# A change to a kernel

A Trainium2 kernel in raw Bass. Each change is traced through the code before it is run; then its result is given, and at the end why.

## The inputs

From the reference program:

~~~python
kernel_name = 'mk_prb_d1_jaxref_r8_040e68'
_drawn_inputs = setup_inputs
def setup_inputs(seed: int=0):
    np.random.seed(seed)
    _w = jnp.asarray
    def _L0_attn_setup():
        import jax, jax.numpy as jnp
        import numpy as np
        from jax import lax
        B, L, H = (2, 128, 256)
        E, N, TR, K = (512, 16, 128, 4)
        key = jax.random.key(seed)
        ks = jax.random.split(key, 10)
        s = lambda d: 1.0 / np.sqrt(d)
        return {'input_states': jax.random.normal(ks[0], (B, L, H), jnp.float32), 'W_in': jax.random.normal(ks[1], (H, 2 * E), jnp.float32) * s(H), 'conv_kernel': jax.random.normal(ks[2], (E, 1, K), jnp.float32) * s(K), 'conv_bias': jax.random.normal(ks[3], (E,), jnp.float32) * 0.01, 'W_x': jax.random.normal(ks[4], (E, TR + 2 * N), jnp.float32) * s(E), 'W_dt': jax.random.normal(ks[5], (TR, E), jnp.float32) * s(TR), 'b_dt': jax.random.normal(ks[6], (E,), jnp.float32) * 0.01, 'W_out': jax.random.normal(ks[7], (E, H), jnp.float32) * s(E), 'A_log': jax.random.uniform(ks[8], (E, N), jnp.float32, 0.0, 2.0), 'D': jax.random.normal(ks[9], (E,), jnp.float32)}
    _L0_attn_in = _L0_attn_setup()
    def _L0_ffn_setup():
        import jax, jax.numpy as jnp
        import numpy as np
        B, S, H, E, K, I = (2, 128, 256, 32, 8, 96)
        key = jax.random.key(seed)
        ks = jax.random.split(key, 5)
        scaled = lambda k, shp, fan: jax.random.normal(k, shp, jnp.float32) * fan ** (-0.5)
        return {'hidden_states': jax.random.normal(ks[0], (B, S, H), jnp.float32), 'router_w': scaled(ks[1], (E, H), H), 'w_gate': scaled(ks[2], (E, H, I), H), 'w_up': scaled(ks[3], (E, H, I), H), 'w_down': scaled(ks[4], (E, I, H), I)}
    _L0_ffn_in = _L0_ffn_setup()
    _d = {'L0_attn_input_states': _L0_attn_in['input_states'], 'L0_attn_W_in': _L0_attn_in['W_in'], 'L0_attn_conv_kernel': _L0_attn_in['conv_kernel'], 'L0_attn_conv_bias': _L0_attn_in['conv_bias'], 'L0_attn_W_x': _L0_attn_in['W_x'], 'L0_attn_W_dt': _L0_attn_in['W_dt'], 'L0_attn_b_dt': _L0_attn_in['b_dt'], 'L0_attn_W_out': _L0_attn_in['W_out'], 'L0_attn_A_log': _L0_attn_in['A_log'], 'L0_attn_D': _L0_attn_in['D'], 'L0_ffn_router_w': _L0_ffn_in['router_w'], 'L0_ffn_w_gate': _L0_ffn_in['w_gate'], 'L0_ffn_w_up': _L0_ffn_in['w_up'], 'L0_ffn_w_down': _L0_ffn_in['w_down']}
    _x0 = _d['L0_attn_input_states']
    _d['L0_attn_input_states'] = jax.random.normal(jax.random.fold_in(jax.random.key(seed), 1), (16, 256, 256), dtype=_x0.dtype)
    del _x0
    return _d
def setup_inputs(seed=0):
    import zlib
    import numpy as np
    out = dict(_drawn_inputs(seed))
    spreads = {}
    factors = {'L0_attn_conv_bias': 8.0, 'L0_attn_b_dt': 22.201}
    for name, (base, spread) in spreads.items():
        noise = np.random.default_rng([zlib.crc32(name.encode()), seed]).standard_normal(out[name].shape)
        drawn = base * np.exp(spread * noise) if base else spread * noise
        out[name] = jnp.asarray(drawn.astype(out[name].dtype))
    for name, factor in factors.items():
        out[name] = (out[name] * factor).astype(out[name].dtype)
    return out
~~~

## The kernel

This version passes the check below. Parts that the changes do not touch are left out, as marked.

~~~python
from contextlib import ExitStack
import concourse.bass as bass
from concourse import mybir
F32 = mybir.dt.float32
F32R = mybir.dt.float32r
ALU = mybir.AluOpType
ACT = mybir.ActivationFunctionType
AX_X = mybir.AxisListType.X
P = 128
def build(nc, x_d, w_in_d, conv_k_d, conv_b_d, w_x_d, w_dt_d, b_dt_d, w_out_d, a_log_d, d_d,
          router_d, w_gate_d, w_up_d, w_down_d, out_d):
    BLOCKS, T, H = x_d.shape
    E, NS = a_log_d.shape
    TAPS = conv_k_d.shape[2]
    R = w_dt_d.shape[0]
    X, _, U = w_gate_d.shape
    TT, HT, ET = T // P, H // P, E // P
    UT = X * U // P
    PAIRS = UT // 2
    TOPK = 8
    assert (TT, HT, ET, R, NS) == (2, 2, 4, P, 16) and BLOCKS % 2 == 0 and UT == 24
    HALVES = [2, 2, 1, 0, 2, 2, 2, 2, 2, 1, 1, 1, 2, 1, 1, 2]
    AHEAD, EARLY = 4, 2
    assert HALVES[0] == 2 and len(HALVES) == NS and sum(HALVES) == 2 * PAIRS
    def halves(s):
        return range(sum(HALVES[:s]), sum(HALVES[:s + 1]))
    PAIR_AT = [s for p in range(PAIRS) for s in range(NS) if 2 * p + 1 in halves(s)]
    def pairs_at(s, first):
        return [p for p in [PAIR_AT.index(s) + (EARLY if first else 0)] if p < PAIRS] if s in PAIR_AT else []
    FRONT = ["xnT", "hid0", "hid1", "logits", "weightsT", "low", "dt0", "dt1", "C"]
    STEP = {"xnT": 1, "hid0": 2, "hid1": 3, "logits": 4, "weightsT": 8, "low": 9, "dt0": 10, "dt1": 11, "C": 12}
    TAP_STEP = (5, 6)
    GATE_STEP = (13, 14)
    BY_SCALAR = [name for name in FRONT if name not in ("xnT", "logits")]
    NF, NA = len(FRONT), len(BY_SCALAR)
    BCH = 2
    CHUNKS = NS // BCH
    RING = 3
    WGROUPS = 4
    def pieces(p):
        found = []
        for t in range(2):
            at = (2 * p + t) * P
            for e in range(at // U, (at + P - 1) // U + 1):
                found.append((t, max(e * U - at, 0), min((e + 1) * U - at, P), e))
        return found
    assert all(len(pieces(p)) == 4 for p in range(PAIRS)) and PAIRS % RING == 0
    with ExitStack() as ctx:
        def sb(name, shape, dtype=F32):
            return ctx.enter_context(nc.sbuf_tensor(name, shape, dtype))
        def pb(name, shape):
            return ctx.enter_context(nc.psum_tensor(name, shape, F32))
        def sem(name):
            return ctx.enter_context(nc.semaphore(name))
        w_gate = [sb(f"w_gate_{x}", [P, HT, UT * P], F32R) for x in ("hi", "lo")]
        w_up = [sb(f"w_up_{x}", [P, HT, UT * P], F32R) for x in ("hi", "lo")]
        w_in = [sb(f"w_in_{x}", [P, HT, 2 * E], F32R) for x in ("hi", "lo")]
        router = [sb(f"router_{x}", [P, HT, X], F32R) for x in ("hi", "lo")]
        w_x = sb("w_x", [P, ET, R + 2 * NS])
        w_dt = sb("w_dt", [P, E])
        w_out = sb("w_out", [P, ET, H])
        ident = sb("ident", [P, P])
        neg_a = sb("neg_a", [P, ET, NS])
        conv_k = sb("conv_k", [P, ET, TAPS])
        conv_b = sb("conv_b", [P, ET])
        b_dt = sb("b_dt", [P, ET])
        d_quarter = sb("d_quarter", [P, ET])
        x_in = sb("x_in", [P, TT, H])
        stats = sb("stats", [P, TT, 6])
        moments = sb("moments", [P, TT, 2])
        var_eps = sb("var_eps", [P, TT])
        minus_half = sb("minus_half", [P, TT])
        eps = sb("eps", [P, TT])
# ... lines 74 to 87 left out
        PAD = TAPS - 1
# ... lines 89 to 96 left out
        b_rep = sb("b_rep", [P, 2, BCH, T])
        rw_rep = sb("rw_rep", [P, RING, 2, T])
        w_down = sb("w_down", [P, RING, 2, H])
        decay = sb("decay", [P, 2, ET, T])
        state = sb("state", [P, 2, ET, T])
        acc = sb("acc", [P, TT, E])
        moe = sb("moe", [P, RING, 2, T])
        res = sb("res", [P, TT, H])
        staging = [x.rearrange("p a b -> p (a b)") for x in (dt[:, 1, :, :], du2[:, 1, :, :], gate2[:, :, :], w_out[:, :, :])]
# ... lines 106 to 110 left out
        rw_dram = nc.dram_tensor("rw_dram", [2, X, T], F32).ap()
        b_dram = nc.dram_tensor("b_dram", [2, NS, T], F32).ap()
# ... lines 113 to 145 left out
        gate_read = sem("gate_read")
        conv_step = sem("conv_step")
        conv_tanh = sem("conv_tanh")
        u2_ready = sem("u2_ready")
        z_ready = sem("z_ready")
        soft_step = sem("soft_step")
        dt_ready = sem("dt_ready")
        du_ready = sem("du_ready")
        b_loaded = [sem(f"b_loaded{c}") for c in range(2)]
        rw_loaded = [sem(f"rw_loaded{m}") for m in range(RING)]
        w_down_loaded = [sem(f"w_down_loaded{m}") for m in range(RING)]
        decay_ready = sem("decay_ready")
        b_ready = sem("b_ready")
        scanned = sem("scanned")
        turned = sem("turned")
        added = sem("added")
        pair_filled = sem("pair_filled")
        pair_tanh = sem("pair_tanh")
        pair_mul = sem("pair_mul")
        pair_ready = sem("pair_ready")
        pair_used = sem("pair_used")
        y_turned = sem("y_turned")
        y_step = sem("y_step")
        y_ready = sem("y_ready")
        out_filled = sem("out_filled")
        res_loaded = sem("res_loaded")
        res_ready = sem("res_ready")
        stored = sem("stored")
        def wait_alone(eng, signal, value):
            if not isinstance(value, int):
                eng.wait_ge(started, 1)
            eng.wait_ge(signal, value)
        splits = [(w_in[0][:, k, :], w_in[1][:, k, :], w_in_d[k * P:(k + 1) * P, :]) for k in range(HT)]
        es, us = X // WGROUPS, X // WGROUPS * U
        for g in range(WGROUPS):
            for dst, src in ((w_gate, w_gate_d), (w_up, w_up_d)):
                for k in range(HT):
                    splits.append((dst[0][:, k, g * us:(g + 1) * us], dst[1][:, k, g * us:(g + 1) * us],
                                   src[g * es:(g + 1) * es, k * P:(k + 1) * P, :].rearrange("e p i -> p e i")))
        PER_STEP = [2, 0, 2, 0, 2, 0, 2, 2, 2, 2] + [0] * (NS - 10)
        IN_MAIN = [4]
        assert sum(PER_STEP) + sum(IN_MAIN) == len(splits)
        SPLIT_AT = [range(sum(PER_STEP[:s]), sum(PER_STEP[:s + 1])) for s in range(NS)]
        MAIN_SPLIT_AT = [range(sum(PER_STEP) + sum(IN_MAIN[:s]), sum(PER_STEP) + sum(IN_MAIN[:s + 1])) for s in range(NS)]
        EARLY_PAIR_STEP = (8, 10)
        def staged_part(k):
            return staging[k % len(staging)][:, 0:splits[k][0].shape[1]]
        def split_lo(eng, k):
            hi, lo, _ = splits[k]
            eng.wait_ge(split_hi, k + 1)
            eng.tensor_tensor(lo, staged_part(k), hi.bitcast(F32), ALU.subtract).then_inc(split[k % 2], 1)
        def wait_split(eng, count):
            for by in split:
                eng.wait_ge(by, count // 2)
        def first_pair(i, p=0):
            return isinstance(i, int) and i == 0 and p == 0
        def filled(i, name):
            return i * NF + FRONT.index(name) + 1
        def read_a(i, name):
            return i * NA + BY_SCALAR.index(name) + 1
        def blocks(eng, body):
            body(0, 0, True, False)
            with eng.Fori(0, (BLOCKS - 2) // 2) as g:
                body(2 * g + 1, 1, False, False)
                body(2 * g + 2, 0, False, False)
            body(BLOCKS - 1, 1, False, True)
        block = ctx.enter_context(nc.Block())
        @block.sync
        def _(sp):
            def tokens(dram, i):
                one = dram[i, :, :] if isinstance(i, int) else dram[bass.ds(i, 1), :, :].rearrange("o t h -> (o t) h")
                return one.rearrange("(c p) h -> p c h", p=P)
            def load_x(i):
                sp.dma_start(x_in[:, :, :], tokens(x_d, i)).then_inc(x_loaded, 16)
            def load_rw(q, p):
                for t, lo, hi, e in pieces(p):
                    sp.dma_start(rw_rep[lo:hi, p % RING, t, :], rw_dram[q, e:e + 1, :].broadcast_to([hi - lo, T])).then_inc(rw_loaded[p % RING], 16)
            def load_down(p, tiles=(0, 1)):
                for t in tiles:
                    rows = w_down_d.rearrange("e i h -> (e i) h")[(2 * p + t) * P:(2 * p + t + 1) * P, :]
                    sp.dma_start(w_down[:, p % RING, t, :], rows).then_inc(w_down_loaded[p % RING], 16)
            load_x(0)
            sp.dma_start(router_rows, router_d).then_inc(w_small_loaded, 16)
            sp.dma_start(neg_a[:, :, :], a_log_d.rearrange("(c p) n -> p c n", p=P)).then_inc(w_small_loaded, 16)
            sp.dma_start(conv_k[:, :, :], conv_k_d.rearrange("(c p) o k -> p c (o k)", p=P)).then_inc(w_small_loaded, 16)
            for dst, src in ((conv_b, conv_b_d), (b_dt, b_dt_d), (d_quarter, d_d)):
                sp.dma_start(dst[:, :], src.rearrange("(c p) -> p c", p=P), allow_slow_non_contiguous=True).then_inc(w_small_loaded, 16)
            for k, (hi, lo, src) in enumerate(splits):
                m = k % len(staging)
                if k >= len(staging):
                    sp.wait_ge(split[k % 2], (k - len(staging)) // 2 + 1)
                dst = staged_part(k)
                if len(src.shape) == 3:
                    dst = dst.rearrange("p (e i) -> p e i", e=es)
                sp.dma_start(dst, src).then_inc(staged[m], 16)
                if k == 13:
                    sp.wait_ge(front_filled, 1)
                    load_x(1)
                    sp.wait_ge(rw_stored, 16)
                    for p in range(2):
                        load_rw(0, p)
                    for p in range(RING):
                        load_down(p)
                if k == 1:
                    sp.dma_start(w_x[:, :, :], w_x_d.rearrange("(k p) e -> p k e", p=P)).then_inc(w_front_loaded, 16)
                    sp.dma_start(w_dt[:, :], w_dt_d).then_inc(w_front_loaded, 16)
            wait_split(sp, len(splits))
            sp.dma_start(w_out[:, :, :], w_out_d.rearrange("(k p) h -> p k h", p=P)).then_inc(w_late_loaded, 16)
            def store(i):
                wait_alone(sp, res_ready, i + 1)
                sp.dma_start(tokens(out_d, i), res[:, :, :]).then_inc(stored, 16)
            def residual(i, first):
                if not first:
                    wait_alone(sp, stored, i * 16)
                sp.dma_start(res[:, :, :], tokens(x_d, i)).then_inc(res_loaded, 16)
            def main(i, q, first, last, ahead):
                for p in range(PAIRS):
                    if p + 2 < PAIRS or not last:
                        if not (first and p == 0):
                            sp.wait_ge(pair_ready, i * PAIRS + p)
                        load_rw(q if p + 2 < PAIRS else 1 - q, (p + 2) % PAIRS)
                    if p == 1 and ahead:
                        sp.wait_ge(front_filled, filled(i + 1, "xnT"))
                        load_x(i + 2)
                    if p == 3 and not first:
                        store(i - 1)
                    if p == 5:
                        residual(i, first)
                    if (p + 2 < PAIRS or not last) and not (first and p == 0):
                        sp.wait_ge(pair_used, i * PAIRS + p)
                        load_down((p + 2) % PAIRS, (0,))
                        if p == 9 and not last:
                            sp.wait_ge(rw_stored, (i + 2) * 16)
                        load_down((p + 2) % PAIRS, (1,))
            main(0, 0, True, False, True)
            with sp.Fori(0, (BLOCKS - 2) // 2 - 1) as g:
                main(2 * g + 1, 1, False, False, True)
                main(2 * g + 2, 0, False, False, True)
            main(BLOCKS - 3, 1, False, False, True)
            main(BLOCKS - 2, 0, False, False, False)
            main(BLOCKS - 1, 1, False, True, False)
            store(BLOCKS - 1)
            sp.wait_ge(stored, BLOCKS * 16)
            sp.wait_ge(rw_stored, BLOCKS * 16)
            sp.wait_ge(b_stored, BLOCKS * 16)
        @block.gpsimd
        def _(pool):
            pool.memset(minus_half[:, :], -0.5).then_inc(started, 1)
            pool.memset(eps[:, :], 1e-5).then_inc(started, 1)
            pool.memset(ident[:, :], 0.0).then_inc(zeroed, 1)
            pool.memset(hp[:, :, :, 0:PAD], 0.0).then_inc(zeroed, 1)
            pool.wait_ge(zeroed, 1)
            pool.affine_select(out=ident[:, :], in_=ident[:, :], compare_op=ALU.not_equal, fill=1.0, base=0,
                               pattern=[[-1, P]], channel_multiplier=1).then_inc(ident_ready, 1)
            def norm(i):
                pool.wait_ge(started, 2)
                pool.wait_ge(moments_ready, i + 1)
                pool.tensor_tensor(var_eps[:, :], moments[:, :, 1], eps[:, :], ALU.add).then_inc(var_ready, 1)
                pool.wait_ge(var_ready, i + 1)
                pool.tensor_tensor(rstd[:, :], var_eps[:, :], minus_half[:, :], ALU.pow).then_inc(rstd_ready, 1)
            def step_input(i, q):
                pool.wait_ge(dt_ready, i + 1)
                pool.tensor_tensor(du2[:, q, :, :], u2[:, q, :, :], dt[:, q, :, :], ALU.mult).then_inc(du_ready, 1)
            def state_input(i, q, n, m):
                if n == 0:
                    pool.wait_ge(du_ready, i + 1)
                if n % BCH == 0:
                    c = n // BCH
                    pool.wait_ge(b_loaded[c % 2], (i * (CHUNKS // 2) + c // 2 + 1) * 16)
                if not (isinstance(i, int) and i == 0 and n < 2):
                    pool.wait_ge(turned, i * NS + n - 1)
                pool.tensor_tensor(state[:, m, :, :], du2[:, q, :, :],
                                   b_rep[:, n // BCH % 2, n % BCH, :][:, None, :].broadcast_to([P, ET, T]), ALU.mult).then_inc(b_ready, 1)
            def weigh(i, p):
                pool.wait_ge(rw_loaded[p % RING], (i * (PAIRS // RING) + p // RING + 1) * 4 * 16)
                pool.wait_ge(pair_mul, i * PAIRS + p + 1)
                pool.tensor_tensor(moe[:, p % RING, :, :], moe[:, p % RING, :, :], rw_rep[:, p % RING, :, :], ALU.mult).then_inc(pair_ready, 1)
            def tap_1(i, q):
                pool.wait_ge(z_ready, i + 1)
                pool.tensor_tensor(conv[:, q, :, :], conv[:, q, :, :], tmp[:, q, :, :], ALU.add).then_inc(conv_step, 1)
            def gated(i, q):
                pool.wait_ge(y_ready, 2 * i + 1)
                pool.tensor_tensor(u2[:, q, :, :], u2[:, q, :, :], gate2[:, :, :], ALU.mult).then_inc(y_ready, 1)
            norm(0)
            for k in range(1, sum(PER_STEP), 2):
                split_lo(pool, k)
                if k == 3:
                    tap_1(0, 0)
            for p in range(2):
                weigh(0, p)
            step_input(0, 0)
            pool.memset(decay[:, :, :, 0:1], 0.0).then_inc(zeroed, 1)
            state_input(0, 0, 0, 0)
            def main(i, q, first, last):
                for s in range(NS):
                    if s == 1:
                        if not first:
                            weigh(i, 0)
                            gated(i - 1, 1 - q)
                    if s < NS - 1:
                        state_input(i, q, s + 1, (s + 1) % 2)
                    elif not last:
                        state_input(i + 1, 1 - q, 0, 0)
                    if not last and s == 0:
                        norm(i + 1)
                    if first:
                        for k in MAIN_SPLIT_AT[s][1::2]:
                            split_lo(pool, k)
                    for p in pairs_at(s - 1, first):
                        if (s > 1 or first) and p < PAIRS - 1:
                            weigh(i, p)
                    if s == 0 and not first:
                        weigh(i - 1, PAIRS - 1)
                    if not last and s == 4:
                        tap_1(i + 1, 1 - q)
                    if not last and s == 14:
                        step_input(i + 1, 1 - q)
            blocks(pool, main)
            weigh(BLOCKS - 1, PAIRS - 1)
            gated(BLOCKS - 1, 1)
        @block.scalar
        def _(act):
            act.wait_ge(w_small_loaded, 6 * 16)
            act.activation(neg_a[:, :, :], neg_a[:, :, :], ACT.Exp).then_inc(a_exp, 1)
            act.wait_ge(router_turned, 1)
            act.activation(router[0][:, :, :], front_ps[:, 0, 0:HT * X].rearrange("p (k e) -> p k e", k=HT), ACT.Copy).then_inc(router_hi, 1)
            def load_b(q, c):
                src = b_dram[q, c * BCH:(c + 1) * BCH, :]
                act.dma_start(b_rep[:, c % 2, :, :], src[None, :, :].broadcast_to([P, BCH, T])).then_inc(b_loaded[c % 2], 16)
            def decays(i, q, n, m):
                if n == 0:
                    act.wait_ge(dt_ready, i + 1)
                if not (isinstance(i, int) and i == 0 and n < 2):
                    act.wait_ge(scanned, i * NS + n - 1)
                for e in range(ET):
                    last = act.activation(decay[:, m, e, 1:T], dt[:, q, e, 1:T], ACT.Exp, scale=neg_a[:, e, n:n + 1])
                last.then_inc(decay_ready, 1)
            def pair(i, p):
                act.wait_ge(pair_filled, i * PAIRS + p + 1)
                if not (isinstance(i, int) and i == 0 and p < RING):
                    act.wait_ge(pair_used, i * PAIRS + p - RING + 1)
                act.activation(moe[:, p % RING, :, :], pair_ps[:, p % 2, 0, :, :], ACT.Tanh, scale=0.5).then_inc(pair_tanh, 1)
            def front(name, i, q):
                act.wait_ge(front_filled, filled(i, name))
                if name == "xnT":
                    act.activation(xnT[0][:, q, :, :], front_ps[:, :, :], ACT.Copy).then_inc(xnT_hi, 1)
                elif name in ("hid0", "hid1"):
                    e = 2 * (name == "hid1")
                    if first_pair(i) and name == "hid0":
                        act.wait_ge(zeroed, 2)
                    act.activation(hp[:, q, e:e + 2, PAD:], front_ps[:, :, :], ACT.Copy).then_inc(front_read_a, 1)
                elif name == "weightsT":
                    act.activation(rwT, front_ps[0:X, 0, :], ACT.Copy).then_inc(front_read_a, 1)
                    act.wait_ge(front_read_a, read_a(i, name))
                    act.dma_start(rw_dram[q, :, :], rwT).then_inc(rw_stored, 16)
                elif name == "low":
                    act.wait_ge(rw_stored, (i + 1) * 16)
                    act.activation(low[:, :], front_ps[:, 0, :], ACT.Copy, scale=0.5)
                    if not first_pair(i):
                        act.wait_ge(b_stored, i * 16)
                    act.activation(bcT[:, :], front_ps[0:2 * NS, 1, :], ACT.Copy, scale=0.5).then_inc(front_read_a, 1)
                    act.wait_ge(front_read_a, read_a(i, name))
                    act.dma_start(b_dram[q, :, :], bcT[0:NS, :]).then_inc(b_stored, 16)
                elif name == "C":
                    act.activation(c_tok[:, q, :, :], front_ps[:, 0, 0:TT * 2 * NS].rearrange("p (t n) -> p t n", t=TT),
                                   ACT.Copy, scale=0.25).then_inc(front_read_a, 1)
                elif name in ("dt0", "dt1"):
                    e = 2 * (name == "dt1")
                    for j in range(2):
                        last = act.activation(conv[:, q, e + j, :], front_ps[:, j, :], ACT.Identity, bias=b_dt[:, e + j:e + j + 1])
                    last.then_inc(front_read_a, 1)
            def gate(i, half):
                act.wait_ge(gate_filled, 2 * i + half + 1)
                if half == 0 and not first_pair(i):
                    act.wait_ge(y_ready, 2 * i)
                act.activation(gate2[:, 2 * half:2 * half + 2, :], front_ps[:, :, :], ACT.Tanh, scale=0.5).then_inc(gate_tanh, 1)
            def router_exp(i):
                act.wait_ge(lmax_ready, i * 2 + 2)
                act.activation(expl[:, :, :], logit[:, :, :], ACT.Exp).then_inc(expl_ready, 1)
            def conv_first(i, q):
                act.wait_ge(front_read_a, read_a(i, "hid1"))
                for e in range(ET):
                    act.activation(tmp[:, q, e, :], hp[:, q, e, 1:1 + T], ACT.Copy, scale=conv_k[:, e, 1:2])
                for e in range(ET):
                    last = act.activation(conv[:, q, e, :], hp[:, q, e, 0:T], ACT.Identity, bias=conv_b[:, e:e + 1], scale=conv_k[:, e, 0:1])
                last.then_inc(z_ready, 1)
            def conv_silu(i, q):
                act.wait_ge(conv_step, i * 3 + 3)
                act.activation(tmp[:, q, :, :], conv[:, q, :, :], ACT.Tanh, scale=0.5).then_inc(conv_tanh, 1)
            def minus_abs_exp(i, q):
                act.wait_ge(front_read_a, read_a(i, "dt1"))
                act.activation(tmp[:, q, :, :], conv[:, q, :, :], ACT.Abs).then_inc(soft_step, 1)
                act.wait_ge(soft_step, 3 * i + 1)
                act.activation(tmp[:, q, :, :], tmp[:, q, :, :], ACT.Exp, scale=-1.0).then_inc(soft_step, 1)
            def softplus(i, q):
                act.wait_ge(soft_step, 3 * i + 2)
                act.activation(tmp[:, q, :, :], tmp[:, q, :, :], ACT.Ln, bias=1.0).then_inc(soft_step, 1)
            def split_part_hi(k):
                act.wait_ge(staged[k % len(staging)], (k // len(staging) + 1) * 16)
                act.activation(splits[k][0], staged_part(k), ACT.Copy).then_inc(split_hi, 1)
            def first_state(i, q):
                if not (isinstance(i, int) and i == 0):
                    act.wait_ge(y_turned, i)
                for c in range(TT):
                    act.wait_ge(turned, i * NS + 1)
                    last = act.activation(acc[:, c, :], turn_ps[:, c, :], ACT.Copy, scale=c_tok[:, q, c, NS:NS + 1])
                last.then_inc(added, 1)
# ... lines 453 to 466 left out
            for s in range(NS):
                front_at(s, 0, 0)
                for k in SPLIT_AT[s]:
                    split_part_hi(k)
                if s in EARLY_PAIR_STEP:
                    pair(0, EARLY_PAIR_STEP.index(s))
            act.wait_ge(b_stored, 16)
            for c in range(2):
# ... lines 475 to 477 left out
            def main(i, q, first, last):
                for s in range(NS):
                    if s < NS - 1:
                        decays(i, q, s + 1, (s + 1) % 2)
                    elif not last:
                        decays(i + 1, 1 - q, 0, 0)
                    for p in pairs_at(s, first):
                        pair(i, p)
                    if s == 1:
                        first_state(i, q)
                    if first:
                        for k in MAIN_SPLIT_AT[s]:
                            split_part_hi(k)
                        if s == 3:
                            wait_split(act, len(splits))
                    if not last:
                        front_at(s, i + 1, 1 - q)
                    if s in GATE_STEP:
                        gate(i, GATE_STEP.index(s))
                    c = (s - 1) // BCH
                    if s % BCH == 1 and (c + 2 < CHUNKS or not last):
                        if c + 2 == CHUNKS:
                            wait_alone(act, b_stored, (i + 2) * 16)
                        act.wait_ge(b_ready, i * NS + (c + 1) * BCH)
                        load_b(q if c + 2 < CHUNKS else 1 - q, (c + 2) % CHUNKS)
            blocks(act, main)
        @block.vector
        def _(dve):
# ... lines 506 to 511 left out
            def norm(i):
                dve.wait_ge(x_loaded, (i + 1) * 16)
                for c in range(TT):
                    last = dve.bn_stats(stats[:, c, :], x_in[:, c, :])
                last.then_inc(stats_ready, 1)
                wait_alone(dve, stats_ready, i + 1)
                for c in range(TT):
                    last = dve.bn_aggr(moments[:, c, :], stats[:, c, :])
                last.then_inc(moments_ready, 1)
            def normed(i):
                dve.wait_ge(rstd_ready, i + 1)
                for c in range(TT):
                    last = dve.tensor_scalar(x_in[:, c, :], x_in[:, c, :], moments[:, c, 0:1], rstd[:, c:c + 1],
                                             ALU.subtract, ALU.mult)
                last.then_inc(xn_ready, 1)
            def turned_lo(i, q):
                dve.wait_ge(xnT_hi, i + 1)
                dve.tensor_tensor(xnT[1][:, q, :, :], front_ps[:, :, :], xnT[0][:, q, :, :].bitcast(F32), ALU.subtract).then_inc(front_read_v, 1)
            def logits(i):
                ps = front_ps[:, 0, 0:TT * X].rearrange("p (t e) -> p t e", t=TT)
                dve.wait_ge(front_filled, filled(i, "logits"))
                dve.tensor_reduce(lmax[:, :], ps, AX_X, ALU.max).then_inc(lmax_ready, 1)
                dve.wait_ge(lmax_ready, 2 * i + 1)
                dve.tensor_tensor(logit[:, :, :], ps, lmax[:, :, None].broadcast_to([P, TT, X]), ALU.subtract).then_inc(lmax_ready, 1)
# ... lines 536 to 553 left out
            def gate(i, half):
                dve.wait_ge(gate_tanh, 2 * i + half + 1)
                g = gate2[:, 2 * half:2 * half + 2, :]
                dve.scalar_tensor_tensor(out=g, in0=g, scalar=1.0, in1=front_ps[:, :, :], op0=ALU.add, op1=ALU.mult).then_inc(gate_read, 1)
            def taps(i, q, k):
                dve.wait_ge(conv_step, 3 * i + k - 1)
                for e in range(ET):
                    last = dve.scalar_tensor_tensor(out=conv[:, q, e, :], in0=hp[:, q, e, k:k + T], scalar=conv_k[:, e, k:k + 1],
                                                    in1=conv[:, q, e, :], op0=ALU.mult, op1=ALU.add)
                last.then_inc(conv_step, 1)
            def silu(i, q):
                dve.wait_ge(conv_tanh, i + 1)
                dve.scalar_tensor_tensor(out=u2[:, q, :, :], in0=tmp[:, q, :, :], scalar=1.0, in1=conv[:, q, :, :],
                                         op0=ALU.add, op1=ALU.mult).then_inc(u2_ready, 1)
            def steps(i, q):
                dve.wait_ge(soft_step, 3 * i + 3)
                dve.scalar_tensor_tensor(out=dt[:, q, :, :], in0=conv[:, q, :, :], scalar=0.0, in1=tmp[:, q, :, :],
                                         op0=ALU.max, op1=ALU.add).then_inc(dt_ready, 1)
            def scan(i, n, m):
                dve.wait_ge(decay_ready, i * NS + n + 1)
                dve.wait_ge(b_ready, i * NS + n + 1)
                h = state[:, m, :, :].rearrange("p e t -> p (e t)")
                dve.tensor_tensor_scan(h, decay[:, m, :, :].rearrange("p e t -> p (e t)"), h, 0.0,
                                       ALU.mult, ALU.add).then_inc(scanned, 1)
            def add_state(i, q, n):
                for c in range(TT):
                    dve.wait_ge(turned, i * NS + n + 1)
                    scale = c_tok[:, q, c, NS + n:NS + n + 1]
                    dve.wait_ge(added, i * NS + n)
                    last = dve.scalar_tensor_tensor(out=acc[:, c, :], in0=turn_ps[:, c, :], scalar=scale,
                                                    in1=acc[:, c, :], op0=ALU.mult, op1=ALU.add)
                last.then_inc(added, 1)
            def pair(i, p):
                dve.wait_ge(pair_tanh, i * PAIRS + p + 1)
                m = moe[:, p % RING, :, :]
                dve.scalar_tensor_tensor(out=m, in0=m, scalar=1.0, in1=pair_ps[:, p % 2, 0, :, :],
                                         op0=ALU.add, op1=ALU.mult).then_inc(y_step, 1)
                dve.wait_ge(y_step, i * PAIRS + p + 1)
                dve.tensor_tensor(m, m, pair_ps[:, p % 2, 1, :, :], ALU.mult).then_inc(pair_mul, 1)
            def gated_sum(i, q):
                dve.wait_ge(y_turned, i + 1)
                for e in range(ET):
                    last = dve.scalar_tensor_tensor(out=u2[:, q, e, :], in0=u2[:, q, e, :], scalar=d_quarter[:, e:e + 1],
                                                    in1=turn_ps[:, e // 2, (e % 2) * T:(e % 2 + 1) * T], op0=ALU.mult, op1=ALU.add)
                last.then_inc(y_ready, 1)
            def total(i):
                dve.wait_ge(out_filled, i + 1)
                dve.wait_ge(res_loaded, (i + 1) * 16)
                dve.tensor_tensor(res[:, :, :], res[:, :, :], out_ps[:, :, :], ALU.add).then_inc(res_ready, 1)
            def front_at(s, i, q):
                if s == 0:
                    normed(i)
                if s == 1:
                    turned_lo(i, q)
                if s == 5:
                    logits(i)
                if s == 7:
                    route(i)
                if s in TAP_STEP:
                    taps(i, q, 2 + TAP_STEP.index(s))
                if s == 8:
                    silu(i, q)
                if s == 13:
                    steps(i, q)
            norm(0)
            for s in range(NS):
                front_at(s, 0, 0)
                for k in SPLIT_AT[s][0::2]:
                    split_lo(dve, k)
                if s in EARLY_PAIR_STEP:
                    pair(0, EARLY_PAIR_STEP.index(s))
            def main(i, q, first, last):
                for s in range(NS):
                    if s - 1 in GATE_STEP:
                        gate(i, GATE_STEP.index(s - 1))
                    if s == 1:
                        if not first:
                            pair(i, 0)
                            gated_sum(i - 1, 1 - q)
                    scan(i, s, s % 2)
                    if s == 0 and not last:
                        norm(i + 1)
                    if s > 1:
                        add_state(i, q, s - 1)
                    elif s == 0 and not first:
                        add_state(i - 1, 1 - q, NS - 1)
                    for p in pairs_at(s - 1, first):
                        if (s > 1 or first) and p < PAIRS - 1:
                            pair(i, p)
                    if s == 0 and not first:
                        pair(i - 1, PAIRS - 1)
                    if not last:
                        front_at(s, i + 1, 1 - q)
                    if first:
                        for k in MAIN_SPLIT_AT[s][0::2]:
                            split_lo(dve, k)
                    if s == 2 and not first:
                        total(i - 1)
            blocks(dve, main)
            end = BLOCKS - 1
            pair(end, PAIRS - 1)
            add_state(end, 1, NS - 1)
            gated_sum(end, 1)
            total(end)
        @block.tensor
        def _(pe):
            pe.wait_ge(ident_ready, 1)
            pe.wait_ge(w_small_loaded, 6 * 16)
            for k in range(HT):
                last = pe.transpose(front_ps[:, 0, k * X:(k + 1) * X], router_rows[:, k * P:(k + 1) * P], ident[0:X, 0:X])
            last.then_inc(router_turned, 1)
            def split_product(out, w, x, start=True, stop=True):
                terms = [(k, a, b) for k in range(HT) for a, b in ((0, 0), (0, 1), (1, 0))]
                for at, (k, a, b) in enumerate(terms):
                    last = pe.matmul(out, w(a, k), x(b, k), start=(at == 0), stop=(at == len(terms) - 1))
                return last
            def front(name, i, q):
                if name == "xnT":
                    if first_pair(i):
                        pe.wait_ge(router_ready, 1)
                    elif not (isinstance(i, int) and i == 1):
                        pe.wait_ge(gate_read, 2 * (i - 1))
                    pe.wait_ge(xn_ready, i + 1)
                    for h in range(HT):
                        for c in range(TT):
                            last = pe.transpose(front_ps[:, h, c * P:(c + 1) * P], x_in[:, c, h * P:(h + 1) * P], ident[:, :])
                elif name == "logits":
                    pe.wait_ge(front_read_a, read_a(i, "hid1"))
                    for c in range(TT):
                        last = split_product(front_ps[:, 0, c * X:(c + 1) * X], lambda a, k: xnT[a][:, q, k, c * P:(c + 1) * P],
                                             lambda b, k: router[b][:, k, :])
                elif name in ("hid0", "hid1"):
                    if name == "hid0":
                        pe.wait_ge(front_read_v, i + 1)
                        if first_pair(i):
                            wait_split(pe, HT)
                    else:
                        pe.wait_ge(front_read_a, read_a(i, "hid0"))
                    for j in range(2):
                        m = 2 * (name == "hid1") + j
                        last = split_product(front_ps[:, j, :], lambda a, k: w_in[a][:, k, m * P:(m + 1) * P],
                                             lambda b, k: xnT[b][:, q, k, :])
                elif name == "weightsT":
                    pe.wait_ge(rw_ready, i + 1)
                    for c in range(TT):
                        last = pe.transpose(front_ps[0:X, 0, c * P:(c + 1) * P], rw[:, c, :], ident[:, :])
                elif name == "low":
                    pe.wait_ge(front_read_a, read_a(i, "weightsT"))
                    if first_pair(i):
                        pe.wait_ge(w_front_loaded, 2 * 16)
                    pe.wait_ge(u2_ready, i + 1)
                    for e in range(ET):
                        last = pe.matmul(front_ps[:, 0, :], w_x[:, e, 0:R], u2[:, q, e, :], start=(e == 0), stop=(e == ET - 1))
                    for e in range(ET):
                        last = pe.matmul(front_ps[0:2 * NS, 1, :], w_x[:, e, R:R + 2 * NS], u2[:, q, e, :],
                                         start=(e == 0), stop=(e == ET - 1))
                elif name == "C":
                    pe.wait_ge(front_read_a, read_a(i, "dt1"))
                    for c in range(TT):
                        last = pe.matmul(front_ps[:, 0, c * 2 * NS:(c + 1) * 2 * NS], bcT[:, c * P:(c + 1) * P],
                                         ident[0:2 * NS, 0:2 * NS], start=True, stop=True)
                elif name in ("dt0", "dt1"):
                    pe.wait_ge(front_read_a, read_a(i, "low" if name == "dt0" else "dt0"))
                    for j in range(2):
                        m = 2 * (name == "dt1") + j
                        last = pe.matmul(front_ps[:, j, :], w_dt[:, m * P:(m + 1) * P], low[:, :], start=True, stop=True)
                last.then_inc(front_filled, 1)
            def gate(i, q, half, last):
                if half == 0:
                    if not last:
                        pe.wait_ge(front_read_a, read_a(i + 1, "C"))
                    else:
                        pe.wait_ge(gate_read, 2 * i)
                else:
                    pe.wait_ge(gate_read, 2 * i + 1)
                for j in range(2):
# ... lines 730 to 733 left out
            def turn(i, n, m):
                pe.wait_ge(scanned, i * NS + n + 1)
                if n > 0:
                    pe.wait_ge(added, i * NS + n)
                elif not (isinstance(i, int) and i == 0):
                    pe.wait_ge(y_ready, 2 * i - 1)
                for c in range(TT):
                    for e in range(ET):
                        last = pe.transpose(turn_ps[:, c, e * P:(e + 1) * P], state[:, m, e, c * P:(c + 1) * P], ident[:, :])
                last.then_inc(turned, 1)
            def turn_y(i):
                pe.wait_ge(added, (i + 1) * NS)
                for e in range(ET):
                    for c in range(TT):
                        at = (e % 2) * T + c * P
                        last = pe.transpose(turn_ps[:, e // 2, at:at + P], acc[:, c, e * P:(e + 1) * P], ident[:, :])
                last.then_inc(y_turned, 1)
            def pair_in(i, q, p, which):
                if isinstance(i, int) and i == 0:
                    group = (2 * p + 1) * WGROUPS // UT
                    wait_split(pe, HT + (group + 1) * 2 * HT)
                if which == 0 and not (isinstance(i, int) and i == 0 and p < 2):
                    pe.wait_ge(pair_mul, i * PAIRS + p - 1)
                for j in range(2):
                    t = 2 * p + j
                    last = split_product(pair_ps[:, p % 2, which, j, :], lambda a, k: (w_gate, w_up)[which][a][:, k, t * P:(t + 1) * P],
                                         lambda b, k: xnT[b][:, q, k, :])
                if which == 1:
                    last.then_inc(pair_filled, 1)
            def pair_out(i, p):
                pe.wait_ge(w_down_loaded[p % RING], (i * (PAIRS // RING) + p // RING + 1) * 2 * 16)
                pe.wait_ge(pair_ready, i * PAIRS + p + 1)
                if p == 0 and not first_pair(i):
                    pe.wait_ge(res_ready, i)
                for j in range(2):
                    for c in range(TT):
                        last = pe.matmul(out_ps[:, c, :], moe[:, p % RING, j, c * P:(c + 1) * P], w_down[:, p % RING, j, :],
                                         start=(p == 0 and j == 0 and c == 0), stop=False, skip_group_check=True)
                last.then_inc(pair_used, 1)
            def project_y(i, q):
                if isinstance(i, int) and i == 0:
                    pe.wait_ge(w_late_loaded, 16)
                pe.wait_ge(y_ready, 2 * i + 2)
                for e in range(ET):
                    for c in range(TT):
                        last = pe.matmul(out_ps[:, c, :], u2[:, q, e, c * P:(c + 1) * P], w_out[:, e, :],
                                         start=False, stop=(e == ET - 1), skip_group_check=True)
                last.then_inc(out_filled, 1)
            for name in FRONT:
                front(name, 0, 0)
                for h in {"logits": (0, 1), "low": (2,), "dt0": (3,), "C": range(4, 2 * AHEAD)}.get(name, ()):
                    pair_in(0, 0, h // 2, h % 2)
            def main(i, q, first, last):
                for s in range(NS):
                    if s == 0 and not first:
                        turn(i - 1, NS - 1, 1)
                    if s > 2:
                        turn(i, s - 1, (s - 1) % 2)
                    for h in halves(s):
                        p, which = h // 2 + (EARLY if first else 0), h % 2
                        if p < PAIRS and not (first and p < AHEAD):
                            pair_in(i, q, p, which)
                        if which == 1 and 2 <= p < PAIRS:
                            pair_out(i, p - 2)
                        elif which == 1 and not first:
                            pair_out(i - 1, PAIRS - 2 + p)
                        if s == 1 and h == min(halves(1)) and not first:
                            turn_y(i - 1)
                    if s in (1, 2):
                        turn(i, s - 1, (s - 1) % 2)
                    if s == 2 and not first:
                        project_y(i - 1, 1 - q)
                    for name in FRONT:
                        if not last and STEP[name] == s:
                            front(name, i + 1, 1 - q)
                    if s in GATE_STEP:
                        gate(i, q, GATE_STEP.index(s), last)
            blocks(pe, main)
            end = BLOCKS - 1
            turn(end, NS - 1, 1)
            pair_out(end, PAIRS - 2)
            pair_out(end, PAIRS - 1)
            turn_y(end)
            project_y(end, 1)
_INS = ['L0_attn_input_states', 'L0_attn_W_in', 'L0_attn_conv_kernel', 'L0_attn_conv_bias', 'L0_attn_W_x',
        'L0_attn_W_dt', 'L0_attn_b_dt', 'L0_attn_W_out', 'L0_attn_A_log', 'L0_attn_D', 'L0_ffn_router_w',
        'L0_ffn_w_gate', 'L0_ffn_w_up', 'L0_ffn_w_down']
def kernel(**inputs):
    import numpy as _np
    import concourse.bacc as _bacc
    from concourse import mybir as _mybir
    from concourse.bass_utils import run_bass_kernel_spmd as _run
    nc = _bacc.Bacc("TRN2", target_bir_lowering=False, num_devices=1)
    arrays, args = {}, []
    for name in _INS:
        a = _np.ascontiguousarray(inputs[name])
        arrays[f"in_{name}_dram"] = a
        args.append(nc.dram_tensor(f"in_{name}_dram", a.shape, _mybir.dt.from_np(a.dtype), kind="ExternalInput").ap())
    shape = inputs['L0_attn_input_states'].shape
    args.append(nc.dram_tensor("out_0_dram", shape, _mybir.dt.float32, kind="ExternalOutput").ap())
    build(nc, *args)
    r = _run(nc, [arrays], core_ids=[0])
    return r.results[0]["out_0_dram"]
~~~

## The check

Each version is built for the chip and then run in the instruction-level simulator with its race detector on. The run must end, and the outputs must be finite and agree with the reference within bounds. A version can fail by a data race, a semaphore race, a deadlock, NaN or inf, wrong values, a read of memory that it has not written, or a refusal by the build. The simulator fills memory that was never written with NaN and refuses most reads of bytes that still belong to an earlier tile.

## Change 1, to the kernel above

~~~diff
--- before.py
+++ after.py
@@ -20,13 +20,13 @@
     TOPK = 8
     assert (TT, HT, ET, R, NS) == (2, 2, 4, P, 16) and BLOCKS % 2 == 0 and UT == 24
     HALVES = [2, 2, 1, 0, 2, 2, 2, 2, 2, 1, 1, 1, 2, 1, 1, 2]
-    AHEAD, EARLY = 4, 2
+    AHEAD, EARLY = 4, 3
+    assert NS == 2 * (PAIRS - AHEAD) and EARLY == AHEAD - 1
     assert HALVES[0] == 2 and len(HALVES) == NS and sum(HALVES) == 2 * PAIRS
-    def halves(s):
-        return range(sum(HALVES[:s]), sum(HALVES[:s + 1]))
-    PAIR_AT = [s for p in range(PAIRS) for s in range(NS) if 2 * p + 1 in halves(s)]
+    def halves(s, first=False):
+        return range(2 * AHEAD + s, 2 * AHEAD + s + 1) if first else range(sum(HALVES[:s]), sum(HALVES[:s + 1]))
     def pairs_at(s, first):
-        return [p for p in [PAIR_AT.index(s) + (EARLY if first else 0)] if p < PAIRS] if s in PAIR_AT else []
+        return [EARLY] if first and s == 0 else [h // 2 for h in halves(s, first) if h % 2 == 1] if s >= 0 else []
     FRONT = ["xnT", "hid0", "hid1", "logits", "weightsT", "low", "dt0", "dt1", "C"]
     STEP = {"xnT": 1, "hid0": 2, "hid1": 3, "logits": 4, "weightsT": 8, "low": 9, "dt0": 10, "dt1": 11, "C": 12}
     TAP_STEP = (5, 6)
@@ -187,7 +187,7 @@
         assert sum(PER_STEP) + sum(IN_MAIN) == len(splits)
         SPLIT_AT = [range(sum(PER_STEP[:s]), sum(PER_STEP[:s + 1])) for s in range(NS)]
         MAIN_SPLIT_AT = [range(sum(PER_STEP) + sum(IN_MAIN[:s]), sum(PER_STEP) + sum(IN_MAIN[:s + 1])) for s in range(NS)]
-        EARLY_PAIR_STEP = (8, 10)
+        EARLY_PAIR_STEP = (8, 10, 13)
         def staged_part(k):
             return staging[k % len(staging)][:, 0:splits[k][0].shape[1]]
         def split_lo(eng, k):
@@ -331,11 +331,12 @@
                 split_lo(pool, k)
                 if k == 3:
                     tap_1(0, 0)
-            for p in range(2):
+            for p in range(EARLY - 1):
                 weigh(0, p)
             step_input(0, 0)
             pool.memset(decay[:, :, :, 0:1], 0.0).then_inc(zeroed, 1)
             state_input(0, 0, 0, 0)
+            weigh(0, EARLY - 1)
             def main(i, q, first, last):
                 for s in range(NS):
                     if s == 1:
@@ -352,7 +353,7 @@
                         for k in MAIN_SPLIT_AT[s][1::2]:
                             split_lo(pool, k)
                     for p in pairs_at(s - 1, first):
-                        if (s > 1 or first) and p < PAIRS - 1:
+                        if s > 1 or first:
                             weigh(i, p)
                     if s == 0 and not first:
                         weigh(i - 1, PAIRS - 1)
@@ -638,7 +639,7 @@
                     elif s == 0 and not first:
                         add_state(i - 1, 1 - q, NS - 1)
                     for p in pairs_at(s - 1, first):
-                        if (s > 1 or first) and p < PAIRS - 1:
+                        if s > 1 or first:
                             pair(i, p)
                     if s == 0 and not first:
                         pair(i - 1, PAIRS - 1)
@@ -783,19 +784,20 @@
                 front(name, 0, 0)
                 for h in {"logits": (0, 1), "low": (2,), "dt0": (3,), "C": range(4, 2 * AHEAD)}.get(name, ()):
                     pair_in(0, 0, h // 2, h % 2)
+            for p in range(AHEAD - 2):
+                pair_out(0, p)
             def main(i, q, first, last):
                 for s in range(NS):
                     if s == 0 and not first:
                         turn(i - 1, NS - 1, 1)
                     if s > 2:
                         turn(i, s - 1, (s - 1) % 2)
-                    for h in halves(s):
-                        p, which = h // 2 + (EARLY if first else 0), h % 2
-                        if p < PAIRS and not (first and p < AHEAD):
-                            pair_in(i, q, p, which)
-                        if which == 1 and 2 <= p < PAIRS:
+                    for h in halves(s, first):
+                        p, which = h // 2, h % 2
+                        pair_in(i, q, p, which)
+                        if which == 1 and p >= 2:
                             pair_out(i, p - 2)
-                        elif which == 1 and not first:
+                        elif which == 1:
                             pair_out(i - 1, PAIRS - 2 + p)
                         if s == 1 and h == min(halves(1)) and not first:
                             turn_y(i - 1)
~~~

### Trace

1. The diff, hunk by hunk.
 - Hunk 1: `EARLY` goes from 2 to 3; `halves(s, first)` gives one half per step in the first block; `pairs_at` changes; `PAIR_AT` goes.
 - Hunk 2: `EARLY_PAIR_STEP` gains 13, so scalar and vector run pair 2 (`moe` slot 2, `pair_ps` 0) in the prologue.
 - Hunk 3: pool keeps `weigh` 0 and 1 and gains `weigh(0, 2)` after `state_input(0, 0, 0, 0)`, before its `main`; semaphores `rw_loaded[2]`, `pair_mul`, `pair_ready`.
 - Hunks 4 and 5: the `p < PAIRS - 1` guard is dropped in pool and vector.
 - Hunk 6: tensor issues `pair_out(0, 0)` and `pair_out(0, 1)` before `main` (`out_ps`, `w_down` slots 0 and 1, `pair_used`), and the loop over halves is simplified.

2. Numbers for the schedule. PAIRS = 24 // 2 = 12 and NS = 16 = 2 * (12 - 4), with EARLY = 3 = AHEAD - 1, so the new assert holds. With `first`, step s takes half 8 + s: s=0 gives half 8, s=1 half 9 (pair 4 complete), s=7 half 15 (pair 7), s=15 half 23 (pair 11). `pairs_at(0, True)` is [3]; odd s gives (8 + s) // 2. `pairs_at(-1, first)` gives [] through `if s >= 0 else []`.

3. Is each pair run once, in order, per engine? Scalar: 0, 1, 2 in the prologue, 3 at s=0, 4 at s=1, 5 at s=3, up to 11 at s=15. Vector: 0, 1, 2, then 3 at s=1, 4 at s=2, 5 at s=4, up to 10 at s=14, and 11 by `pair(i - 1, PAIRS - 1)` at the next s=0. Pool follows with `weigh` likewise. Every pair appears once.

4. Does dropping `p < PAIRS - 1` add a second pair 11? Pair 11 belongs to step 15 (the cumulative HALVES before step 15 is 22, so it takes 22 and 23). The loops ask for `pairs_at(s - 1, first)`, at most step 14, which gives pair 10. No duplicate. In later blocks `pairs_at(0)` is [0] at s=1, excluded by `s > 1 or first` and supplied by the special case.

5. Tensor side, first block. The prologue gives pairs 0 to 3: "logits" halves 0 and 1, "low" 2, "dt0" 3, "C" 4 to 7. `pair_in(0, 0, 2, 0)` waits `pair_mul >= 1` and pair 3 waits 2, met by vector pairs 0 and 1 at steps 8 and 10. The new `pair_out(0, 0)` waits `w_down_loaded[0] >= 32` and `pair_ready >= 1`. SP loads those slots at k == 13 with `for p in range(RING): load_down(p)`, and pool's `weigh(0, 0)` comes early. In `main`, `pair_out(i, p - 2)` starts at pair 4 with pair_out 2, so all of 0 to 11 are issued, the last two in the next block. The order is complete.

6. Weight splits for the new tensor order: pair 9 asks for `wait_split(pe, 18)`, now at s=10; splits 14 to 17 are made at `main` s=0. No problem from that side alone. Pair 2 in the prologue asks for 2 + 4 = 6 splits, fewer than the 14 of the prologue.

7. Now the new `weigh(0, 2)`. It waits `rw_loaded[p % RING]`, slot 2, for (0 + 0 + 1) * 4 * 16 = 64. Who writes `rw_rep` slot 2 first? At k == 13 SP runs `for p in range(2): load_rw(0, p)`, which fills only slots 0 and 1. Pair 2's load is `load_rw(q if p + 2 < PAIRS else 1 - q, (p + 2) % PAIRS)` in `main(0, ...)` at p = 0. It has no `pair_ready` wait there, because `first and p == 0`. Could it be issued while pool is still in its prologue?

8. Before SP's `main` stand, in program order, the rest of the split loads (k = 14 to 17), then `wait_split(sp, len(splits))`, then the `w_out` load. `wait_split` demands `split[0] >= 9` and `split[1] >= 9`, since len(splits) = 2 + 4 * 2 * 2 = 18.

9. Who raises `split[1]`? Only `split_lo(eng, k)` with odd k. Pool's prologue loop `for k in range(1, sum(PER_STEP), 2)` has sum(PER_STEP) = 14, so it does k = 1, 3, 5, 7, 9, 11, 13: seven increments. Vector takes `[0::2]` of even-start ranges, so even k only. The remaining 15 and 17 are `MAIN_SPLIT_AT[0][1::2]`, run by pool inside `main` at s=0.

10. The resulting chain. Pool is at `weigh(0, EARLY - 1)`, before `blocks(pool, main)`, waiting for `rw_loaded[2] >= 64`. That needs SP's `load_rw(0, 2)`. SP stands at `wait_split`, with `split[1]` at 7 against 9. Increments 8 and 9 need pool's `split_lo` for 15 and 17, which follow the blocked `weigh` in pool's own stream. A wait holds up the instructions behind it on that engine. The cycle is pool to SP to pool.

11. Could another load fill slot 2? `load_rw` is local to SP. Every later count for slot 2, such as 128 for pair 5, assumes exactly one load of four DMAs per use, and SP's `main` supplies pairs 2 to 11 and then 0 and 1 of the next block. An additional load in the omitted scalar lines would upset that count. The printed lines show no other increment of `rw_loaded`.

12. Was the order open before? In the earlier text pair 2 sat in `pairs_at(0, first)`, so `weigh(0, 2)` came at s=1, after `split_lo` 15 and 17 at s=0. Moving it ahead closes the cycle.

13. Other places, briefly. Vector's prologue `pair(0, 2)` needs `pair_tanh >= 3`; scalar's `pair(0, 2)` at step 13 needs `pair_filled >= 3`, given after "C" is filled by tensor at step 12's work, with no `pair_used` wait since p < RING. Scalar's `pair(0, 3)` needs `pair_used >= 1`, from the new `pair_out(0, 0)`. The bodies of `front_at` for scalar and of `route` are left out, so their exact places stay unjudged; the cycle in step 10 does not depend on them.

14. Weighing. The cycle holds on every schedule: it depends on program order on two queues and semaphore counts 7 against 9 and 0 against 64. No race or wrong value found ranks before it. The forecast is a hang in the prologue, with pool waiting for `rw_loaded[2]` and SP for `split[1]`.

Verdict before the run: it deadlocks (chance of passing: 3 in 100).

### Result

The version deadlocked.

~~~text
DeadlockException: Deadlock detected!
simulate(): machine quiescent with 47 timeline(s) still parked — deadlock:
  core 0 I-111: parked on SemWait { wait: SyncWait { sync_type: semaphore, id: 108, ant_name: Some("split_by_vector"), wait_mode: sem_ge_imm, wait_value: Some(9), wait_reg: None }, receive_overhead_ns: 0 }
  core 0 I-1537: parked on SemWait { wait: SyncWait { sync_type: semaphore, id: 156, ant_name: Some("turned"), wait_mode: sem_ge_imm, wait_value: Some(1), wait_reg: None }, receive_overhead_ns: 8 }
  core 0 I-2538: parked on SemWait { wait: SyncWait { sync_type: semaphore, id: 122, ant_name: Some("rstd_ready"), wait_mode: sem_ge_imm, wait_value: Some(2), wait_reg: None }, receive_overhead_ns: 7 }
  core 0 I-3872: parked on SemWait { wait: SyncWait { sync_type: semaphore, id: 161, ant_name: Some("pair_ready"), wait_mode: sem_ge_imm, wait_value: Some(3), wait_reg: None }, receive_overhead_ns: 29 }
[cut]
~~~

## Trying a fix

Step 10 found the blocked pool `weigh`. The message corrects its final link: `split_by_vector` 9 is likely SP's `split[0]` wait; vector waits for `rstd_ready` 2, due from pool's `norm(1)`. Tensor lacks `pair_ready` 3, scalar likely `turned` 1. The message is cut.

~~~diff
--- before.py
+++ after.py
@@ -243,5 +243,5 @@
                     load_x(1)
                     sp.wait_ge(rw_stored, 16)
-                    for p in range(2):
+                    for p in range(RING):
                         load_rw(0, p)
                     for p in range(RING):
@@ -264,5 +264,5 @@
                         if not (first and p == 0):
                             sp.wait_ge(pair_ready, i * PAIRS + p)
-                        load_rw(q if p + 2 < PAIRS else 1 - q, (p + 2) % PAIRS)
+                            load_rw(q if p + 2 < PAIRS else 1 - q, (p + 2) % PAIRS)
                     if p == 1 and ahead:
                         sp.wait_ge(front_filled, filled(i + 1, "xnT"))
~~~

Pair 2's weights now arrive before `wait_split`, so `weigh(0, 2)` finishes and pool reaches `norm(1)` and its last splits. Skipping the load at the first `p == 0` keeps four DMAs per slot use: 64 for pair 2, then 128 for pair 5 behind `pair_ready` 3. Slot 2 has no earlier reader. The left-out `front_at` bodies could still hide an order fault at step 13; the printed waits show none. Chance of passing: 88 in 100.

The patched version passed the check.

The run confirms that the deadlock is gone and that no second fault showed in the check; the patched version was not run on a chip.

The patch cures the fault and keeps the early `weigh`. Its two hunks were not tested apart. By the printed waits, placing that `weigh` after Pool's `norm(1)` and its last splits would also do (not run), but undoes that line.

## Why change 1 failed

The rule comes from the code: a wait in an engine's own stream holds every later instruction of that stream, those that other engines need included.

Before the change, `weigh(0, 2)` came at Pool's s = 1, so both `norm(1)` and Pool's last splits stood ahead of it.

A chip would hang too: the Trainium skill's page on hangs names unsatisfiable semaphore waits (not run).

The trace in hindsight. Step 12 with steps 7 and 8 decided it: the early `weigh` needs a load that SP issues only after `wait_split`.

Step 10 names the wrong wait in "SP stands at `wait_split`, with `split[1]` at 7 against 9": SP stops first at `split[0]`, also 7 against 9. Step 14 repeats it in "SP for `split[1]`". The odd-split edge is real but would come second; step 9 set vector's even splits aside without asking where 14 and 16 stand.

Step 4's "at most step 14, which gives pair 10" holds for the later blocks only: in the first block step 14 takes half 22 and gives no pair, and step 13 gives pair 10. Its "takes 22 and 23" likewise fits later blocks only: in the first block step 15 takes half 23 alone. The conclusion, no duplicate, stands.

To carry over. When a consumer is moved earlier in its engine's stream, find where its producer is issued, and check every wait ahead of that producer for increments that come after the moved consumer, directly or through a third engine.
